# A change to a kernel

A Trainium2 kernel in Tile for eight cores. Each change is traced through the code before it is run; then its result is given, and at the end why.

## The inputs

From the reference program:

~~~python
kernel_name = 'mk_conv_attn_hybrid_d2_conv_nhwc384_0b9d5f'
~~~

The reference program's inputs, by name, type and shape, before any split over the cores:

~~~text
x: bfloat16 [8, 32, 32, 384]
L0_conv_qkv_w: bfloat16 [384, 1152]
L0_conv_qkv_b: bfloat16 [1152]
L0_conv_proj_w: bfloat16 [384, 384]
L0_conv_proj_b: bfloat16 [384]
L0_conv_rel_pos_h: bfloat16 [63, 64]
L0_conv_rel_pos_w: bfloat16 [63, 64]
L1_attn_Wq: bfloat16 [384, 384]
L1_attn_Wk: bfloat16 [384, 384]
L1_attn_Wv: bfloat16 [384, 384]
L1_attn_Wo: bfloat16 [384, 384]
L1_attn_bo: bfloat16 [384]
L1_ffn_c_fc_1: bfloat16 [1536, 32]
L1_ffn_c_fc_2: bfloat16 [1, 12]
L1_ffn_c_proj_1: bfloat16 [32, 1536]
L1_ffn_c_proj_2: bfloat16 [12, 1]
~~~

## The kernel

This version passes the check below. Parts that the changes do not touch are left out, as marked.

~~~python
import numpy as np
from contextlib import ExitStack
from concourse import bass, mybir
from concourse.kernels.custom_comms.operand import get_peer_info
from concourse.libnrt import ArmIdentity
BF = mybir.dt.bfloat16
F32 = mybir.dt.float32
ACT = mybir.ActivationFunctionType
ALU = mybir.AluOpType
ET = mybir.EngineType
T = 1024
C = 384
NS = 8
# ... lines 14 to 17 left out
class Sched:
# ... lines 19 to 26 left out
    def op(self, eng, fn, deps=(), acq=(), rel=(), t=0.0, tbl=None):
        o = dict(eng=eng, fn=fn, deps=[d for d in deps if d is not None], acq=acq, rel=rel, t=t, tbl=tbl,
                 i=len(self.ops), end=None)
        self.ops.append(o)
        for r in rel:
            self.nrel[r] = self.nrel.get(r, 0) + 1
        return o
    def run(self, window=60.0):
        free, table = {}, None
        todo = list(self.ops)
        while todo:
            cands = []
            for o in todo:
# ... lines 40 to 52 left out
                for e, d in o["eng"].items():
                    st = t
                    for p in o["deps"]:
                        st = max(st, p["end"] + (180 if p["on"] != e else (0 if e in ("PE", "ACT") else 60)))
                    st = max(st, free.get(e, 0.0))
# ... lines 58 to 65 left out
            lo = min(c[0] for c in cands)
# ... lines 67 to 84 left out
    def slot(self, key):
        return self.held[key][0][1]
def kernel(tc, ins, outs):
    nc = tc.nc
    out = outs[0]
    with ExitStack() as es:
# ... lines 91 to 97 left out
        x_sb = per.tile([128, NS, C], BF, name="x_sb")
# ... lines 99 to 101 left out
        qaug, kaug = aug[:, 0], aug[:, 1]
        misc = per.tile([128, 12288], BF, name="misc")
        xT = misc[:, 0:3072].rearrange("p (k t) -> p k t", k=3)
        xn1T = xT
        wqkv = misc[:, 3072:6528].rearrange("p (k n) -> p k n", k=3)
        fc1 = misc[:, 6528:6912].rearrange("p (f a) -> p f a", f=12)
        pj1 = misc[0:32, 6912:8448]
        gmat = misc[:, 8448:9600].rearrange("p (k n) -> p k n", k=3)
        evs = [aug[:, i].rearrange("p h t -> p (h t)").rearrange("p (r s f) -> p r s f", r=8, s=2) for i in range(2)]
        evs += [misc[:, i * 6144:(i + 1) * 6144].rearrange("p (r s f) -> p r s f", r=8, s=2) for i in range(2)]
        pT = [per.tile([128, NS, T], BF, name=f"pT{i}") for i in range(2)]
# ... lines 113 to 118 left out
        hTb = [per.tile([128, 12, 256], BF, name=f"hT{i}") for i in range(2)]
        obs = [per.tile([128, 2, C], BF, name=f"ob{i}") for i in range(4)]
        xv = ins["x"][:, :, :, :].rearrange("b h w c -> (b h w) c").rearrange("(s p) c -> p s c", p=128)
        ident = cst.tile([128, 128], BF, name="ident")
# ... lines 123 to 173 left out
        es.enter_context(tc.manual_schedule(engines={ET.PE, ET.Activation, ET.DVE, ET.Pool}))
# ... lines 175 to 181 left out
        shift = cst.tile([128, 1], F32, name="shift")
        nc.gpsimd.memset(shift[:], -40.0)
        ones = cst.tile([128, 1], BF, name="ones")
        nc.gpsimd.memset(ones[:], 1.0)
        flall = cst.tile([1, 8, 16], F32, name="flall")
# ... lines 187 to 189 left out
        cmask = cst.tile([128, 128], BF, name="cmask")
# ... lines 191 to 193 left out
        nc.scalar.activation(out=dummy[:], in_=mhalf[:, 0:1], func=ACT.Exp)
        def build(safe):
            S = Sched({"S": 2, "g": 4, "pT": 2, "p1": 4, "aT": 4, "xn": 3, "ty": 2, "to": 2, "hT": 2})
            ccs = ExitStack()
            op = S.op
            G = lambda key: [("g", key)]
            PT = {}
            def ps(kind, key, shape, dt):
                i = S.slot(key)
                shp = [128, 1024] if kind == "S" else [128, 512]
                t = psp.tile(shape, dt, name=f"{kind}{i}", tag=f"{kind}{i}")
                PT[key] = t
                return t
            def eng(e):
                return {"DVE": nc.vector, "Pool": nc.gpsimd}[e]
            def copy(e, o, i):
                if e == "ACT":
                    nc.scalar.copy(out=o, in_=i)
                else:
                    eng(e).tensor_copy(out=o, in_=i)
            def small(name, shape, dt=F32):
# ... lines 215 to 224 stand in the diff
                        pt = ps("g", key, [128, 512], BF)
                        for j in range(4):
# ... lines 227 to 245 stand in the diff
                def f(e):
                    pt = ps("S", name, [128, 1024], F32)
                    for j in range(n):
                        nc.tensor.matmul(pt[:, 0:cols], lhsT=xT[:, 0, 0:128], rhs=xT[:, 0, 0:cols], start=True, stop=True)
# ... lines 250 to 258 stand in the diff
                    for n, (k, q) in enumerate(mms):
                        nc.tensor.matmul(gst[:, m, :], lhsT=gmat[:, k, m * 128:(m + 1) * 128], rhs=q[:, k, :],
                                         start=(n == 0), stop=(n == len(mms) - 1))
            gst_ = op({"PE": 350}, f_gst, deps=[agg], acq=G("gst"))
            gs = small("gs", [128, 3])
            gv = small("gv", [128, 3])
# ... lines 265 to 275 stand in the diff
                   deps=[a])
            warmup("warm1", 4, 512, [gst_])
            for hf in range(2):
                for k in range(3):
                    def f(e, k=k, hf=hf):
# ... lines 281 to 287 stand in the diff
            rt = []
            for i in () if safe else range(2):
                def f(e, i=i):
                    pt = ps("g", ("rt", i), [128, 64], BF)
                    nc.tensor.transpose(pt[:, 0:63], relhw[:, i, :, :].rearrange("p a c -> p (a c)"), ident[0:63, 0:63])
                a = op({"PE": 60}, f, acq=G(("rt", i)), t=6500.0)
                rt.append(op({"ACT": 110}, lambda e, i=i: copy(e, relT[:, i, :], PT["rt", i][:, 0:63]),
                             deps=[a], rel=[("rt", i)]))
            def f_bq(e):
                nc.gpsimd.tensor_copy(out=bqk[:], in_=qkb[:, 0:2, :])
                nc.gpsimd.tensor_scalar(out=bqk[:, 1, :], in0=bqk[:, 1, :], scalar1=SCALE, scalar2=None, op0=ALU.mult)
            bq = None if safe else op({"Pool": 300}, f_bq, t=7000.0)
            QE = {}
            def qk0(hp, w, hf):
                fs = slice(hf * 512, (hf + 1) * 512)
                key = ("qk", hp, w, hf)
                def f(e):
                    p = ps("g", key, [128, 512], F32)
                    for k in range(3):
                        nc.tensor.matmul(p[:], lhsT=wqkv[:, k, w * C + hp * 128:w * C + (hp + 1) * 128],
                                         rhs=xT[:, k, fs], start=(k == 0), stop=(k == 2))
                a = op({"PE": 800}, f, deps=nh(hf), acq=G(key))
                dst = qaug if w == 0 else kaug
                sc = 1.0 if w == 0 else SCALE
                def g(e):
                    for par in range(2):
                        rr = slice(64 * par, 64 * par + 64)
                        o, i, b = dst[rr, 2 * hp + par, fs], PT[key][rr], bqk[rr, w, hp:hp + 1]
                        if e == "ACT":
                            nc.scalar.activation(out=o, in_=i, func=ACT.Identity, bias=b, scale=sc)
                        else:
                            nc.vector.tensor_scalar(out=o, in0=i, scalar1=sc, scalar2=b, op0=ALU.mult, op1=ALU.add)
                opts = {"DVE": 1316, "ACT": 1142} if hp == 0 else {"DVE": 1316}
                QE[hp, w, hf] = op(opts, g, deps=[a, bq], rel=[key])
            RE = {}
            def rel0(hp, hf, mid=None):
                keys = [("rel", hp, hf, par) for par in range(2)]
                prev, b0 = [], hf * 512
                for half in range(2):
                    def f(e, half=half):
                        if half == 0:
                            for k in keys:
                                ps("g", k, [128, 512], F32)
                        for i in range(16):
                            for par in range(2):
                                rows = slice(64 * par, 64 * par + 64)
                                q = qaug[rows, 2 * hp + par, :]
                                p0 = 64 * (1 - par)
                                t = PT[keys[par]]
                                if i % 2 == 0:
                                    h = 8 * half + i // 2
                                    cs = slice(h * 32, h * 32 + 32)
                                    nc.tensor.matmul(t[p0:p0 + 32, cs], lhsT=relT[rows, 0, hf * 16 + h:hf * 16 + h + 32],
                                                     rhs=q[:, b0 + h * 32:b0 + h * 32 + 32])
                                w = 16 * half + i
                                nc.tensor.matmul(t[p0 + 32:p0 + 64, bass.ds(w, 16, step=32)],
                                                 lhsT=relT[rows, 1, w:w + 32], rhs=q[:, bass.ds(b0 + w, 16, step=32)])
# ... lines 345 to 355 left out
            VE = {}
            def v0(s):
                key = ("v0", s)
                def f(e):
                    p = ps("g", key, [128, C], F32)
                    for k in range(3):
                        nc.tensor.matmul(p[:], lhsT=xT[:, k, s * 128:(s + 1) * 128], rhs=wqkv[:, k, 2 * C:],
                                         start=(k == 0), stop=(k == 2))
                a = op({"PE": 600}, f, deps=nh(s // 4), acq=G(key))
                VE[s] = op({"DVE": 469}, lambda e: nc.vector.tensor_tensor(
                    out=vaug[:, s, :, 0:64], in0=PT[key][:].rearrange("p (h d) -> p h d", h=NH),
                    in1=vb[:].rearrange("p (h d) -> p h d", h=NH), op=ALU.add), deps=[a], rel=[key])
            EX = {}
            def s0(h, kt):
                key = ("s0", h, kt)
                def f(e):
                    p = ps("S", key, [128, T], F32)
                    for hf in range(2):
                        nc.tensor.matmul(p[:, hf * 512:(hf + 1) * 512], lhsT=kaug[:, h, kt * 128:(kt + 1) * 128],
                                         rhs=qaug[:, h, hf * 512:(hf + 1) * 512], start=True, stop=True)
                deps = [QE[h // 2, w, hf] for w in range(2) for hf in range(2)] + [RE[h, hf] for hf in range(2)]
                a = op({"PE": 540}, f, deps=deps, acq=[("S", key)])
                EX[h, kt] = op({"ACT": 920}, lambda e: nc.scalar.activation(
                    out=pT[S.slot(("pT", h))][:, kt, :], in_=PT[key][:], func=ACT.Exp,
                    bias=shift[:, 0:1]), deps=[a, EX.get((h, 0))],
                    acq=[("pT", ("pT", h))] if kt == 0 else (), rel=[key], tbl="exp")
            NM = [0]
            def pack(src, n, scale, prev, first, dst, slotkey, key):
# ... lines 384 to 387 left out
                def fmax(e):
                    nc.vector.reduce_max(out=nm, in_=PT[key][:, 0:n * 128], axis=mybir.AxisListType.X)
                    nc.vector.tensor_scalar(out=nm, in0=nm, scalar1=-scale, scalar2=None, op0=ALU.mult)
                a = op({"DVE": 1300}, fmax, deps=prev)
                def fexp(e):
                    p = hTb[S.slot(pk_)][:].rearrange("p a b -> p (a b)")
                    nc.scalar.activation(out=p[:, 0:n * 128], in_=PT[key][:, 0:n * 128], func=ACT.Exp, bias=nm,
                                         scale=scale)
                a = op({"ACT": 920}, fexp, deps=[a], acq=[("hT", pk_)], rel=[key], tbl="exp")
                kg = [("pk", key, q) for q in range((n + 3) // 4)]
                def ftr(e):
                    p = hTb[S.slot(pk_)][:].rearrange("p a b -> p (a b)")
                    for q, k_ in enumerate(kg):
                        pt = ps("g", k_, [128, 512], BF)
                        for i in range(4 * q, min(n, 4 * q + 4)):
                            nc.tensor.transpose(pt[:, (i % 4) * 128:(i % 4 + 1) * 128], p[:, i * 128:(i + 1) * 128],
                                                ident[:])
                a = op({"PE": 600}, ftr, deps=[a], acq=[("g", k_) for k_ in kg], rel=[pk_])
                def fcp(e):
# ... lines 407 to 412 stand in the diff
                    p = ps("S", key, [128, T], F32)
                    for hf in range(2):
                        nc.tensor.matmul(p[:, hf * 512:(hf + 1) * 512], lhsT=qaug[:, h, s * 128:(s + 1) * 128],
                                         rhs=kaug[:, h, hf * 512:(hf + 1) * 512], start=True, stop=True)
                deps = [QE[h // 2, w, hf] for w in range(2) for hf in range(2)] + [RE[h, hf] for hf in range(2)]
                a = op({"PE": 540}, f, deps=deps, acq=[("S", key)])
                EX[h, s] = pack(None, NS, 1.0, [a], EX.get((h, 0)),
                                lambda kt: pT[S.slot(("pT", h))][:, kt, s * 128:(s + 1) * 128],
                                ("pT", ("pT", h)), key)
            PN = {}
            def pv0(h, s):
                g, j = divmod(s, 4)
                key = ("po", h, g)
                def f(e):
                    if j == 0:
                        ps("g", key, [128, 4, 65], F32)
                    pt = pT[S.slot(("pT", h))]
# ... lines 430 to 436 stand in the diff
                    def n(e):
                        po = PT[key]
                        rz = rbuf[:, 0, g * 4:(g + 1) * 4, h:h + 1]
                        nc.vector.reciprocal(rz, po[:, :, 64:65])
# ... lines 441 to 447 stand in the diff
                if safe:
                    return
# ... lines 450 to 459 stand in the diff
                        for i in range(12):
                            nc.tensor.transpose(pt[:, i * 32:(i + 1) * 32], pj1[:, i * 128:(i + 1) * 128], ident[0:32, 0:32])
                    o = lambda: pj1T[:].rearrange("p a b -> p (a b)")
# ... lines 463 to 478 stand in the diff
                        pv0(h - 1, kt)
                    if par == 0 and hp < 2 and kt in (1, 3, 5, 7):
                        qk0(hp + 1, *divmod((kt - 1) // 2, 2))
                    if par == 1 and hp < 2 and kt in (0, 3):
                        rel0(hp + 1, kt // 3)
                    if h == 4 and kt % 2 == 0:
                        prep(kt // 2)
                    if h == 2:
                        X1[kt] = op({"Pool": 864}, lambda e, s=kt: nc.gpsimd.tensor_tensor(
                            out=x1[:, s, :], in0=x_sb[:, s, :], in1=pb[:], op=ALU.add), t=15000.0)
            for s in range(NS):
                pv0(NH - 1, s)
            def tpose(src, deps, name, dst=None, dkeys=()):
                key = ("t", name)
                def f(e):
                    pt = ps("g", key, [128, 3, 128], BF)
                    for k in range(3):
                        nc.tensor.transpose(pt[:, k, :], src(k), ident[:])
                a = op({"PE": 230}, f, deps=deps, acq=G(key), rel=dkeys)
                return op({"ACT": 371, "DVE": 280}, lambda e: copy(e, dst(), PT[key][:]), deps=[a], rel=[key],
                          acq=[("aT", ("aT", name))] if dst is None else ())
            def tao(s, deps, name):
                key, k2 = ("t", name), ("aT", name)
                def f(e):
                    pt = ps("g", key, [128, 3, 128], BF)
                    for k in range(3):
                        nc.tensor.transpose(pt[:, k, :], ao[:, s, k * 128:(k + 1) * 128], ident[:])
                a = op({"PE": 230}, f, deps=deps, acq=G(key))
                return op({"ACT": 371, "DVE": 280}, lambda e: copy(e, aTb[S.slot(k2)][:], PT[key][:]), deps=[a],
                          acq=[("aT", k2)], rel=[key])
            def proj(s, wt, deps, name):
                key, k2 = ("pj", name), ("aT", name)
                def f(e):
                    p = ps("g", key, [128, C], F32)
                    for k in range(3):
                        nc.tensor.matmul(p[:], lhsT=aTb[S.slot(k2)][:, k, :], rhs=wt[:, k, :], start=(k == 0), stop=(k == 2))
                a = op({"PE": 600}, f, deps=deps, acq=G(key), rel=[k2])
                return op({"DVE": 469}, lambda e: nc.vector.tensor_tensor(
                    out=x1[:, s, :], in0=PT[key][:], in1=x1[:, s, :], op=ALU.add), deps=[a], rel=[key])
            def ln_stats(s, dep, name):
                mvs, stt, rs = small("mv" + name, [128, 2]), small("st" + name, [128, 6]), small("rs" + name, [128, 1])
                def f(e):
                    nc.vector.bn_stats(out=stt[:], in_=x1[:, s, :])
                    nc.vector.bn_aggr(out=mvs[:], in_=stt[:])
# ... lines 523 to 527 left out
            TX, QK, V1, BO = {}, {}, {}, {}
            def a_unit(s):
# ... lines 530 to 532 left out
                mvs, rs, b, c = ln_stats(s, a, f"1_{s}")
                k2 = ("xn", s)
                def f(e):
                    nc.vector.tensor_scalar(out=xnb[S.slot(k2)][:], in0=x1[:, s, :], scalar1=mvs[:, 0:1],
                                            scalar2=rs[:, 0:1], op0=ALU.subtract, op1=ALU.mult)
                d = op({"DVE": 400}, f, deps=[c], acq=[("xn", k2)])
                BO[s] = op({"Pool": 864}, lambda e: nc.gpsimd.tensor_tensor(out=x1[:, s, :], in0=x1[:, s, :], in1=bo1[:],
                                                                          op=ALU.add), deps=[d])
                key = ("tx", s)
                def f2(e):
                    pt = ps("g", key, [128, 3, 128], BF)
# ... lines 544 to 552 left out
                    def f(e, hp=hp, key=key):
                        p = ps("g", key, [128, 2, 256], F32)
                        for w, wt in enumerate((wq1, wk1)):
                            for k in range(3):
                                nc.tensor.matmul(p[:, w, :], lhsT=wt[:, k, hp * 128:(hp + 1) * 128], rhs=xn1T[:, k, ts],
                                                 start=(k == 0), stop=(k == 2))
# ... lines 559 to 563 left out
                    def f(e, s=s, key=key):
                        p = ps("g", key, [128, C], F32)
                        for k in range(3):
                            nc.tensor.matmul(p[:], lhsT=xn1T[:, k, s * 128:(s + 1) * 128], rhs=wv1[:, k, :],
                                             start=(k == 0), stop=(k == 2))
# ... lines 569 to 573 left out
            def attn1(c, hp):
# ... lines 575 to 583 left out
                            def f(e, s=s, par=par, key=key):
                                p = ps("S", key, [128, T], F32)
                                pr = slice(64 * par, 64 * par + 64)
                                w = (s + 1) * 128
                                for b in range(0, w, 512):
                                    e_ = min(w, b + 512)
                                    dg = e_ == w
                                    nc.tensor.matmul(p[:, b:e_], lhsT=qk1[pr, hp, 0, s * 128:(s + 1) * 128],
                                                     rhs=qk1[pr, hp, 1, b:e_], start=True, stop=not dg)
                                    if dg:
                                        nc.tensor.matmul(p[:, w - 128:w], lhsT=ident[:], rhs=cmask[:], start=False,
                                                         stop=True)
# ... lines 596 to 600 left out
                for j in () if safe else range(c + 1):
# ... lines 602 to 604 left out
                    def f(e, j=j, key=key, last=last):
                        p = ps("S", key, [128, 2, 512], F32)
                        for i in range(2):
                            kt = 2 * j + i
                            n, q0 = (128, c * 256 + 128) if last and i == 1 else (256, c * 256)
                            for par in range(2):
                                pr = slice(64 * par, 64 * par + 64)
                                nc.tensor.matmul(p[:, par, i * 256:i * 256 + n],
                                                 lhsT=qk1[pr, hp, 1, kt * 128:(kt + 1) * 128],
                                                 rhs=qk1[pr, hp, 0, q0:q0 + n], start=True, stop=True)
# ... lines 615 to 625 left out
                def fp(e, first, lo, hi):
                    if first:
                        ps("g", key, [128, 2, 2, 65], F32)
                    po, pt = PT[key], p1[S.slot(pk)]
# ... lines 630 to 638 left out
                if c:
                    a = op({"PE": 34 * 8 * c}, lambda e: fp(e, True, 0, 2 * c), deps=(exs if safe else exs[:-1]) + vd, acq=G(key))
                    a = op({"PE": 204}, lambda e: fp(e, False, 2 * c, nk), deps=[a, m], rel=[pk])
                else:
                    a = op({"PE": 204}, lambda e: fp(e, True, 0, nk), deps=[m] + exs + vd, acq=G(key), rel=[pk])
                EXL[c, hp] = exs[-1]
                def fn(e):
                    po = PT[key]
                    rz = rbuf[:, 1, 2 * c:2 * c + 2, 2 * hp:2 * hp + 2]
                    nc.vector.reciprocal(rz, po[:, :, :, 64])
                    nc.vector.tensor_tensor(
                        out=ao[:, 2 * c:2 * c + 2, hp * 128:(hp + 1) * 128].rearrange("p s (a d) -> p s a d", a=2),
                        in0=po[:, :, :, 0:64], in1=rz.unsqueeze(3).to_broadcast([128, 2, 2, 64]), op=ALU.mult)
                N1[c, hp] = op({"DVE": 560}, fn, deps=[a], rel=[key])
            c2s = small("c2s", [128, 1])
            wok = small("wok", [128, 3, 32], BF)
            wokf = small("wokf", [128, 3, 32])
            YP = {}
            def wk(k):
                if safe:
                    return
                ky = ("ty", "w", k)
                a = op({"Pool": 864}, lambda e: nc.gpsimd.tensor_tensor(
                    out=tyb[S.slot(ky)][:], in0=wo1[:, k, :].rearrange("p (a b) -> p a b", b=12),
                    in1=c2[:].unsqueeze(1).to_broadcast([128, 32, 12]), op=ALU.mult), acq=[("ty", ky)], t=30000.0)
                a = op({"DVE": 469}, lambda e: nc.vector.reduce_sum(
                    out=wokf[:, k, :], in_=tyb[S.slot(ky)][:], axis=mybir.AxisListType.X), deps=[a], rel=[ky])
                YP["w", k] = op({"Pool": 150}, lambda e: nc.gpsimd.tensor_copy(out=wok[:, k, :], in_=wokf[:, k, :]), deps=[a])
            def y_pre(s):
                ky = ("ty", s)
                y = small(f"y{s}", [128, 32])
                ym = op({"Pool": 864, "DVE": 469}, lambda e: eng(e).tensor_tensor(
                    out=tyb[S.slot(ky)][:], in0=x1[:, s, :].rearrange("p (a b) -> p a b", b=12),
                    in1=c2[:].unsqueeze(1).to_broadcast([128, 32, 12]), op=ALU.mult), deps=[BO[s]], acq=[("ty", ky)])
                YP[s] = op({"DVE": 469}, lambda e: nc.vector.reduce_sum(out=y[:], in_=tyb[S.slot(ky)][:],
                                                                     axis=mybir.AxisListType.X), deps=[ym], rel=[ky])
                YP["t", s] = y
            C2S = None if safe else op({"DVE": 90}, lambda e: nc.vector.reduce_sum(out=c2s[:], in_=c2[:], axis=mybir.AxisListType.X), t=16000.0)
            ov = out.rearrange("r h w c -> r (h w) c")
# ... lines 678 to 683 stand in the diff
                    a = tao(s, [N1[c, hp] for hp in range(3)], f"d{s}")
                    key, k2 = ("pj", f"d{s}"), ("aT", f"d{s}")
                    kq = ("yq", s)
                    y, mc = YP["t", s], small(f"mc{s}", [128, 1])
                    def f(e, key=key, kq=kq, k2=k2):
                        p = ps("g", key, [128, C], F32)
                        q = ps("g", kq, [128, 32], F32)
                        for k in range(3):
                            nc.tensor.matmul(p[:], lhsT=aTb[S.slot(k2)][:, k, :], rhs=wo1[:, k, :],
                                             start=(k == 0), stop=(k == 2))
                        for k in range(3):
                            nc.tensor.matmul(q[:], lhsT=aTb[S.slot(k2)][:, k, :], rhs=wok[:, k, :],
                                             start=(k == 0), stop=(k == 2))
                    a = op({"PE": 680}, f, deps=[a, BO[s]] + [YP.get(("w", k)) for k in range(3)], acq=[("g", key), ("g", kq)],
                           rel=[k2])
                    yq = op({"DVE": 110}, lambda e, y=y, kq=kq: nc.vector.tensor_tensor(
                        out=y[:], in0=PT[kq][:], in1=y[:], op=ALU.add), deps=[a, YP[s]], rel=[kq])
# ... lines 701 to 719 stand in the diff
                hs = []
                for g in range(3):
                    key = ("h", c, g)
# ... lines 723 to 730 stand in the diff
                fin = []
                for i in range(2):
                    s = 2 * c + i
                    key, kt_ = ("z", s), ("to", s)
                    z = small(f"z{s}", [128, 32])
                    def f(e, i=i, key=key):
                        pz = ps("g", key, [128, 32], F32)
                        for q in range(12):
                            nc.tensor.matmul(pz[:], lhsT=hTb[S.slot(kh)][:, q, i * 128:(i + 1) * 128], rhs=pj1T[:, q, :],
                                             start=(q == 0), stop=(q == 11))
                    a = op({"PE": 310}, f, deps=hs, acq=G(key), rel=[kh])
                    a = op({"DVE": 100, "ACT": 90}, lambda e, z=z, key=key: copy(e, z[:], PT[key][:]), deps=[a], rel=[key])
                    a = op({"Pool": 864, "DVE": 469}, lambda e, z=z, kt_=kt_: eng(e).tensor_tensor(
                        out=tob[S.slot(kt_)][:], in0=z[:].unsqueeze(2).to_broadcast([128, 32, 12]),
                        in1=p2[:].unsqueeze(1).to_broadcast([128, 32, 12]), op=ALU.mult), deps=[a], acq=[("to", kt_)])
                    fin.append(op({"Pool": 864, "DVE": 469}, lambda e, s=s, i=i, kt_=kt_: eng(e).tensor_tensor(
                        out=obs[c][:, i, :], in0=tob[S.slot(kt_)][:].rearrange("p a b -> p (a b)"), in1=x1[:, s, :],
                        op=ALU.add), deps=[a], rel=[kt_]))
# ... lines 749 to 756 stand in the diff
                        rank = arm.logical % 8
                        base = arm.logical - rank
                        if rank:
                            to = get_peer_info(arm.pa, PA[base])
                            cc.remote_dma(ev[:, rank], obs[c][:], remote_sem=recv, pid=to.peer_pid,
                                          routing_id=to.peer_routing_id, dma_engine_mask=to.peer_dma_mask)
                        else:
                            total = sum(get_peer_info(PA[base + q], arm.pa).peer_dma_mask.bit_count()
                                        for q in range(1, 8))
                            if c == FIRST:
                                cc.wait_entry_barrier(synchronizes=[ev])
                            cc.wait_inc(recv, total, acquire=[ev])
                    for i in range(2):
                        r0 = c * 256 + i * 128
                        nc.sync.dma_start(out=ov[0, r0:r0 + 128, :], in_=obs[c][:, i, :])
                        for lo, hi in ((1, 4), (4, 8)):
                            nc.sync.dma_start(
                                out=ov[lo:hi, r0:r0 + 128, :].rearrange("r p c -> p r c"),
                                in_=ev[:, lo:hi, i, :])
                SENT.append(op({"Pool": 100}, f, deps=fin))
                FINS.extend(fin)
            for k in range(3):
                wk(k)
            for i in range(4):
                S.preheld("p1", i, ("pT", 4 + i // 2))
            for c in range(4):
                a_unit(2 * c)
                a_unit(2 * c + 1)
                qkv1(c)
                for hp in range(3):
# ... lines 787 to 792 stand in the diff
                fl = small("fl", [128, 2, 96])
                flr, flb = small("flr", [128, 1]), small("flb", [128, 1], BF)
                def f(e):
                    rb = rbuf[:].rearrange("p a s h -> p (a s h)")
                    nc.vector.tensor_scalar(out=fl[:, 0, :], in0=rb, scalar1=1e-30, scalar2=None, op0=ALU.is_ge)
                    nc.vector.scalar_tensor_tensor(out=fl[:, 1, :], in0=rb, scalar=1e25, in1=fl[:, 0, :], op0=ALU.is_le,
                                                   op1=ALU.mult)
                    nc.vector.tensor_reduce(out=flr[:], in_=fl[:, 1, :], axis=mybir.AxisListType.X, op=ALU.min)
                    nc.vector.tensor_copy(out=flb[:], in_=flr[:])
                a = op({"DVE": 800}, f, deps=[N1[c, hp] for c in range(4) for hp in range(3)])
                def f(e):
                    p = ps("g", "flag", [1, 1], F32)
                    nc.tensor.matmul(p[:], lhsT=flb[:], rhs=ones[:], start=True, stop=True)
                a = op({"PE": 60}, f, deps=[a], acq=G("flag"))
                a = op({"DVE": 80}, lambda e: nc.vector.tensor_scalar(
                    out=flg[:], in0=PT["flag"][:].to_broadcast([1, 16]), scalar1=1.0, scalar2=None, op0=ALU.mult),
                    deps=[a], rel=["flag"])
                def f(e):
                    inc = CC[0].remote_dma_broadcast_einops(flall[:], flg[:], remote_sem=CC[0].sems[4],
                                                            repeat="R p f -> S p R f")
                    CC[0].wait_inc(CC[0].sems[4], inc, acquire=[flall[:]])
                a = op({"Pool": 110}, f, deps=[a] + SENT[:1])
                def f(e):
                    flm = small("flm", [1, 1])
                    nc.vector.tensor_reduce(out=flm[:], in_=flall[:, :, 0], axis=mybir.AxisListType.X, op=ALU.min)
                    nc.vector.tensor_scalar(out=flm[:], in0=flm[:], scalar1=127.5, scalar2=None, op0=ALU.is_lt)
                    nc.vector.tensor_copy(out=flgi[:], in_=flm[:])
                op({"DVE": 400}, f, deps=[a] + FINS, t=0.0)
            S.run()
            ccs.close()
        build(False)
        bad = nc.values_load(flgi[0:1, 0:1], min_val=0, max_val=1)
        with tc.If(bad == 1):
            nc.sync.dma_start(out=gmat[:], in_=cgm.rearrange("(k p) n -> p k n", p=128))
            nc.sync.dma_start(out=wqkv[:], in_=wv_)
            for par in range(2):
                rows = slice(64, 128) if par == 0 else slice(0, 64)
                nc.sync.dma_start(out=kv[rows, :, par, :], in_=coh[:, :].unsqueeze(1).to_broadcast([64, 3, T]))
            build(True)
~~~

## The check

Each version is built for the chip and then run in the instruction-level simulator with its race detector on. The run must end, and the outputs must be finite and agree with the reference within bounds. A version can fail by a data race, a semaphore race, a deadlock, NaN or inf, wrong values, a read of memory that it has not written, or a refusal by the build. The simulator fills memory that was never written with NaN and refuses most reads of bytes that still belong to an earlier tile. Tile gives a tile its slot at its first write; tiles of one tag take their slots in the order in which the code first writes them, while other ready work may be reordered; a deadlock over slots is found when the kernel is built. The race detector takes semaphore waits and drains, with what follows from them, as order. Queue order serves between TensorE's matmuls and transposes, except in the row-tile case below; on another engine it does not order a compute instruction's write after an earlier compute instruction's read, whatever the distance. It also counts as data races, when nothing orders them, two engines on one PSUM bank and 32-partition quadrant, reads included; two matmuls from different row tiles of one tiling mode into one bank and quadrant; and two Pool instructions in which different Q7 cores both read or both write the same 16 partitions, the cores being counted from each operand's start partition. A wait on an engine's compute instruction covers its earlier compute instructions. Most reads of SBUF or PSUM bytes last written under another tensor's name are refused, padding included.

## Change 1, to the kernel above

~~~diff
--- before.py
+++ after.py
@@ -215,10 +215,23 @@
                 if name not in cache:
                     cache[name] = cst.tile(shape, dt, name=name)
                 return cache[name]
-            st = small("st", [128, 3, 2, 6])
-            nrm = {}
-            bns = []
+            xsum = []
+            def gram(hf):
+                def f(e):
+                    if hf == 0:
+                        ps("g", "gram", [128, 3, 129], F32)
+                    g = PT["gram"]
+                    for s in range(4 * hf, 4 * hf + 4):
+                        for k in range(3):
+                            xs = x_sb[:, s, k * 128:(k + 1) * 128]
+                            nc.tensor.matmul(g[:, k, 0:128], lhsT=xs, rhs=xs, start=(s == 0 and k == 0), stop=False)
+                            nc.tensor.matmul(g[:, k, 128:129], lhsT=xs, rhs=ones[:], start=False,
+                                             stop=(s == 7 and k == 2))
+                xsum.append(op({"PE": 1500}, f, deps=xsum[-1:], acq=G("gram") if hf == 0 else (),
+                               t=3400.0 + 1100 * hf))
+            nrm, xe = {}, {}
             for hf in range(2):
+                gram(hf)
                 for k in range(3):
                     key = ("tr", k, hf)
                     def f(e, k=k, hf=hf, key=key):
@@ -227,19 +240,20 @@
                             s = hf * 4 + j
                             nc.tensor.transpose(pt[:, j * 128:(j + 1) * 128], x_sb[:, s, k * 128:(k + 1) * 128], ident[:])
                     a = op({"PE": 430}, f, acq=G(key), t=3400.0 + 1100 * hf)
-                    b = op({"ACT": 478}, lambda e, k=k, hf=hf, key=key: copy(e, xT[:, k, hf * 512:(hf + 1) * 512], PT[key][:]),
+                    xe[k, hf] = op({"ACT": 478}, lambda e, k=k, hf=hf, key=key: copy(e, xT[:, k, hf * 512:(hf + 1) * 512], PT[key][:]),
                            deps=[a], rel=[key])
-                    bns.append(op({"DVE": 602}, lambda e, k=k, hf=hf: nc.vector.bn_stats(
-                        out=st[:, k, hf, :], in_=xT[:, k, hf * 512:(hf + 1) * 512]), deps=[b]))
-            mvx = small("mvx", [128, 3, 3])
-            hi, lo = small("hi", [128, 3, 3], BF), small("lo", [128, 3, 3], BF)
+            mvx = small("mvx", [128, 3, 2])
+            hi, lo = small("hi", [128, 3, 2], BF), small("lo", [128, 3, 2], BF)
+            gscr = small("gscr", [128, 128], BF)
             def f_agg(e):
+                g = PT["gram"]
                 for k in range(3):
-                    nc.vector.bn_aggr(out=mvx[:, k, 0:2], in_=st[:, k, :, :].rearrange("p a b -> p (a b)"))
-                nc.vector.tensor_mul(mvx[:, :, 2], mvx[:, :, 0], mvx[:, :, 0])
+                    nc.vector.scalar_tensor_tensor(out=gscr[:], in0=g[:, k, 0:128], scalar=1.0, in1=ident[:],
+                                                   op0=ALU.mult, op1=ALU.mult, accum_out=mvx[:, k, 1:2])
+                nc.vector.tensor_copy(out=mvx[:, :, 0], in_=g[:, :, 128])
                 nc.vector.tensor_copy(out=hi[:], in_=mvx[:])
                 nc.vector.tensor_tensor(out=lo[:], in0=mvx[:], in1=hi[:], op=ALU.subtract)
-            agg = op({"DVE": 900}, f_agg, deps=bns)
+            agg = op({"DVE": 1200}, f_agg, deps=xsum[1:], rel=["gram"])
             def warmup(name, n, cols, deps):
                 if safe:
                     return None
@@ -250,9 +264,9 @@
                 a = op({"PE": n * cols / 1.2}, f, deps=deps, acq=[("S", name)])
                 op({"ACT": 70}, lambda e: nc.scalar.copy(out=dummy[:], in_=PT[name][:, 0:1]), deps=[a], rel=[name])
                 return a
-            w0 = warmup("warm0", 5, 512, bns[4:5])
+            w0 = None
             def f_gst(e):
-                gst = ps("g", "gst", [128, 3, 3], F32)
+                gst = ps("g", "gst", [128, 3, 2], F32)
                 for m in range(3):
                     ks = [k for k in range(3) if abs(k - m) < 2]
                     mms = [(k, q) for q in (hi, lo) for k in ks]
@@ -265,11 +279,10 @@
             gu = small("gu", [128, 3])
             def f_gs(e):
                 g = PT["gst"]
-                nc.vector.tensor_scalar(out=gs[:], in0=g[:, :, 0], scalar1=1.0 / 12, scalar2=None, op0=ALU.mult)
-                nc.vector.reduce_sum(out=gv[:], in_=g[:, :, 1:3], axis=mybir.AxisListType.X)
+                nc.vector.tensor_scalar(out=gs[:], in0=g[:, :, 0], scalar1=1.0 / (12 * T), scalar2=None, op0=ALU.mult)
                 nc.vector.tensor_mul(gu[:], gs[:], gs[:])
-                nc.vector.scalar_tensor_tensor(out=gv[:], in0=gv[:], scalar=1.0 / 12, in1=gu[:], op0=ALU.mult,
-                                               op1=ALU.subtract)
+                nc.vector.scalar_tensor_tensor(out=gv[:], in0=g[:, :, 1], scalar=1.0 / (12 * T), in1=gu[:],
+                                               op0=ALU.mult, op1=ALU.subtract)
                 nc.vector.tensor_scalar(out=gv[:], in0=gv[:], scalar1=0.0, scalar2=1e-5, op0=ALU.max, op1=ALU.add)
             a = op({"DVE": 700}, f_gs, deps=[gst_], rel=["gst"])
             a = op({"Pool": 824}, lambda e: nc.gpsimd.tensor_tensor(out=gv[:], in0=gv[:], in1=mhalf[:, 0:3], op=ALU.pow),
@@ -281,7 +294,7 @@
                         v = xT[:, k, hf * 512:(hf + 1) * 512]
                         eng(e).tensor_scalar(out=v, in0=v, scalar1=gs[:, k:k + 1], scalar2=gv[:, k:k + 1],
                                              op0=ALU.subtract, op1=ALU.mult)
-                    nrm[k, hf] = op({"DVE": 320}, f, deps=[a])
+                    nrm[k, hf] = op({"DVE": 320}, f, deps=[a, xe[k, hf]])
             nh = lambda hf: [nrm[k, hf] for k in range(3)]
             relT = small("relT", [128, 2, 63], BF)
             bqk = small("bqk", [128, 2, 3])
@@ -407,6 +420,21 @@
                     for i in range(n):
                         nc.vector.tensor_copy(out=dst(i), in_=PT[kg[i // 4]][:, (i % 4) * 128:(i % 4 + 1) * 128])
                 return op({"DVE": 150 * n}, fcp, deps=[a, first], acq=[slotkey] if first is None else (), rel=kg)
+            EH = {0: [], 1: []}
+            def s0_first(u):
+                hf, p2_ = divmod(u, 4)
+                key = ("s0", 0, u)
+                def f(e):
+                    p = ps("S", key, [128, T], F32)
+                    for i in range(2):
+                        kt = 2 * p2_ + i
+                        nc.tensor.matmul(p[:, i * 512:(i + 1) * 512], lhsT=kaug[:, 0, kt * 128:(kt + 1) * 128],
+                                         rhs=qaug[:, 0, hf * 512:(hf + 1) * 512], start=True, stop=True)
+                a = op({"PE": 540}, f, deps=[QE[0, 0, hf], RE[0, hf], QE[0, 1, p2_ // 2]], acq=[("S", key)])
+                EH[hf].append(op({"ACT": 920}, lambda e: nc.scalar.activation(
+                    out=pT[S.slot(("pT", 0))][:, 2 * p2_:2 * p2_ + 2, hf * 512:(hf + 1) * 512],
+                    in_=PT[key][:].rearrange("p (a b) -> p a b", a=2), func=ACT.Exp, bias=shift[:, 0:1]),
+                    deps=[a] + EH[0][:1], acq=[("pT", ("pT", 0))] if u == 0 else (), rel=[key], tbl="exp"))
             def s0_safe(h, s):
                 key = ("ss", h, s)
                 def f(e):
@@ -430,7 +458,7 @@
                     for kt in range(NS):
                         nc.tensor.matmul(PT[key][:, j, :], lhsT=pt[:, kt, s * 128:(s + 1) * 128], rhs=vaug[:, kt, h, :],
                                          start=(kt == 0), stop=(kt == NS - 1))
-                deps = [EX[h, kt] for kt in range(NS)] + [VE[i] for i in range(NS)] + ([PN[h, s - 1]] if j else [])
+                deps = (EH[g] if h == 0 and not safe else [EX[h, kt] for kt in range(NS)]) + [VE[i] for i in range(NS)] + ([PN[h, s - 1]] if j else [])
                 rel = [("pT", h)]
                 PN[h, s] = op({"PE": 270}, f, deps=deps, acq=G(key) if j == 0 else (), rel=rel)
                 if j == 3:
@@ -441,7 +469,7 @@
                         nc.vector.tensor_tensor(out=ao[:, g * 4:(g + 1) * 4, h * 64:(h + 1) * 64], in0=po[:, :, 0:64],
                                                 in1=rz.to_broadcast([128, 4, 64]), op=ALU.mult)
                     PN[h, "n", g] = op({"DVE": 560}, n, deps=[PN[h, s]], rel=[key])
-            fc1T = small("fc1T", [32, 12, 128], BF)
+            fc1T = small("fc1T", [128, 3, 128], BF)
             pj1T = small("pj1T", [128, 12, 32], BF)
             PREP = []
             def prep(g):
@@ -450,10 +478,9 @@
                 key = ("prep", g)
                 if g < 3:
                     def f(e):
-                        pt = ps("g", key, [32, 512], BF)
-                        for j in range(4):
-                            nc.tensor.transpose(pt[:, j * 128:(j + 1) * 128], fc1[:, g * 4 + j, :], ident[:])
-                    o = lambda: fc1T[:, g * 4:(g + 1) * 4, :].rearrange("p a b -> p (a b)")
+                        pt = ps("g", key, [128, 128], BF)
+                        nc.tensor.transpose(pt[:], fc1[:, g * 4:(g + 1) * 4, :].rearrange("p a b -> p (a b)"), ident[:])
+                    o = lambda: fc1T[:, g, :]
                 else:
                     def f(e):
                         pt = ps("g", key, [128, 12 * 32], BF)
@@ -463,16 +490,19 @@
                 a = op({"PE": 300}, f, acq=G(key), t=25000.0)
                 PREP.append(op({"DVE": 330}, lambda e: copy(e, o(), PT[key][:]), deps=[a], rel=[key]))
             qk0(0, 0, 0)
+            rel0(0, 0, lambda: qk0(0, 1, 0))
+            qk0(0, 1, 1)
             qk0(0, 0, 1)
-            rel0(0, 0, lambda: qk0(0, 1, 0))
-            v0(0)
-            rel0(0, 1, lambda: qk0(0, 1, 1))
+            rel0(0, 1, lambda: v0(0))
             v0(1)
             X1 = {}
             for h in range(NH):
                 hp, par = divmod(h, 2)
                 for kt in range(NS):
-                    (s0_safe if safe else s0)(h, kt)
+                    if h == 0 and not safe:
+                        s0_first(kt)
+                    else:
+                        (s0_safe if safe else s0)(h, kt)
                     if h == 0 and kt < 6:
                         v0(kt + 2)
                     if h > 0:
@@ -678,6 +708,9 @@
             CC, FIRST, SENT, FINS = [], 0, [], []
             PA = {ArmIdentity(k, n=128).logical: ArmIdentity(k, n=128).pa for k in range(128)}
             HD = lambda c: [EXL[2, 2]] if c < 2 else [EXL[3, 2]]
+            def opencc(e):
+                CC.append(ccs.enter_context(tc.collective(
+                    replica_groups=[list(range(8))], shared_outs=evs + [flall[:]], sems=5)))
             def ffn(c):
                 ybs, yops = [], []
                 for s in (2 * c, 2 * c + 1):
@@ -701,19 +734,20 @@
                     a = op({"DVE": 469}, lambda e, s=s, key=key: nc.vector.tensor_tensor(
                         out=x1[:, s, :], in0=PT[key][:], in1=x1[:, s, :], op=ALU.add), deps=[a, YP[s]], rel=[key])
                     mvs, rs, b, r_ = ln_stats(s, a, f"2_{s}")
-                    yb = small(f"yb{s}", [128, 32], BF)
+                    yb = small(f"yb{s}", [128, 4, 32], BF)
                     def f(e, y=y, mc=mc, rs=rs, yb=yb, mvs=mvs):
                         nc.vector.tensor_mul(mc[:], mvs[:, 0:1], c2s[:])
-                        nc.vector.tensor_scalar(out=yb[:], in0=y[:], scalar1=mc[:, 0:1], scalar2=rs[:, 0:1],
+                        nc.vector.tensor_scalar(out=yb[:], in0=y[:].unsqueeze(1).to_broadcast([128, 4, 32]),
+                                            scalar1=mc[:, 0:1], scalar2=rs[:, 0:1],
                                                 op0=ALU.subtract, op1=ALU.mult)
                     yops.append(op({"DVE": 340}, f, deps=[yq, r_, C2S]))
                     ybs.append(yb)
                 key = ("ty", "p", c)
-                yT = small(f"yT{c}", [32, 256], BF)
+                yT = small(f"yT{c}", [128, 256], BF)
                 def f(e, key=key):
-                    pt = ps("g", key, [32, 256], BF)
+                    pt = ps("g", key, [128, 256], BF)
                     for i in range(2):
-                        nc.tensor.transpose(pt[:, i * 128:(i + 1) * 128], ybs[i][:], ident[:])
+                        nc.tensor.transpose(pt[:, i * 128:(i + 1) * 128], ybs[i][:].rearrange("p a b -> p (a b)"), ident[:])
                 a = op({"PE": 140}, f, deps=yops, acq=G(key))
                 yt = op({"DVE": 200}, lambda e, key=key: copy(e, yT[:], PT[key][:]), deps=[a], rel=[key])
                 kh = ("hT", c)
@@ -723,8 +757,10 @@
                     def f(e, g=g, key=key):
                         ph = ps("S", key, [128, 4, 256], F32)
                         for j in range(4):
-                            nc.tensor.matmul(ph[:, j, :], lhsT=fc1T[:, g * 4 + j, :], rhs=yT[:], start=True, stop=True)
-                    a = op({"PE": 540}, f, deps=[yt] + PREP + HD(c), acq=[("S", key)])
+                            rr = slice(32 * j, 32 * j + 32)
+                            nc.tensor.matmul(ph[:, j, :], lhsT=fc1T[rr, g, :], rhs=yT[rr, :], start=True, stop=True,
+                                             tile_position=(32 * j, 0))
+                    a = op({"PE": 360}, f, deps=[yt] + PREP + HD(c), acq=[("S", key)])
                     hs.append(op({"ACT": 920}, lambda e, g=g, key=key: nc.scalar.activation(
                         out=hTb[S.slot(kh)][:, g * 4:(g + 1) * 4, :], in_=PT[key][:], func=ACT.Gelu), deps=[a] + hs[:1],
                         acq=[("hT", kh)] if g == 0 else (), rel=[key], tbl="gelu"))
@@ -749,8 +785,7 @@
                 def f(e):
                     ev = evs[c]
                     if not CC:
-                        CC.append(ccs.enter_context(tc.collective(
-                            replica_groups=[list(range(8))], shared_outs=evs + [flall[:]], sems=5)))
+                        opencc(e)
                     cc = CC[0]
                     recv = cc.sems[c]
                     for arm in tc.SwitchCoreId([ET.Pool], n=128):
@@ -787,6 +822,7 @@
                     attn1(c, hp)
                 for s in (2 * c, 2 * c + 1):
                     y_pre(s)
+            op({"Pool": 60}, opencc, deps=[QK[c, hp] for c in range(4) for hp in range(3)] + [V1[s] for s in range(NS)])
             for c in range(4):
                 ffn(c)
             if not safe:
~~~

### Trace

1. Hunks in order.
- Statistics: `bn_stats` on `xT` goes; `gram(hf)` accumulates x·xᵀ and column sums into a "g" tile, [128,3,129] fp32. `mvx`, `hi`, `lo` become [128,3,2]; `gscr` is new; `agg` releases "gram".
- `w0` becomes None; `gst` is [128,3,2]; `f_gs` rescales by 1/(12·T).
- `nrm` gains the dependency `xe[k, hf]`.
- `s0_first(u)`: head 0's scores by query half, "S" slots, `pT` slot.
- `pv0` takes `EH[g]` for head 0.
- `fc1T` goes from [32,12,128] to [128,3,128]; `prep` does one full transpose per g.
- The `qk0`/`rel0` calls are reordered; head 0 uses `s0_first`.
- `opencc` is split out and called by a new Pool op after `QK` and `V1`.
- `ffn`: `yb` is [128,4,32], `yT` is [128,256]; the first FFN matmul uses four row tiles with `tile_position=(32 * j, 0)`.

2. Gram bank. 3·129·4 = 1548 bytes, inside one 2048-byte bank. Does `start=False` on untouched columns accumulate stale data? The first matmul, s=0, k=0, has `start=True`. The Trainium skill's PSUM page says such a matmul clears the bits of the whole bank over the written quadrants, here all four. The s=0 matmuls into k=0 column 128, k=1 and k=2 therefore overwrite. At s=1 they add; at s=7, k=2 the last has `stop=True`. All use 128 rows, so there is one row tile. The slot is taken at hf=0 and released by `agg`, whose dependency `xsum[1:]` is the second half, itself chained on the first. Transposes use the other "g" slots. This closes.

3. `f_agg`. `in0=g[:, k, 0:128]` is the only PSUM tensor input and `ident` is in SBUF, which is legal for VectorE. Multiplying by the identity and accumulating yields the diagonal, the sum of squares, in `mvx[:, k, 1:2]`; `mvx[:, :, 0]` takes the three sums from column 128. Both columns are written before `hi` is copied. The old columns were mean, variance and mean², with a 1/12 scale. Sums over T=1024 with 1/(12·T) give the same mean and second moment, and `gu` is subtracted once. Arithmetic agrees.

4. `nrm` writes `xT` in place. Formerly the chain through `bns` implied the evacuation; now `deps=[a, xe[k, hf]]` names it directly. The gram matmuls read `x_sb`, not `xT`, so there is no early overwrite. `warmup` reads `xT` too, but warm1 depends on `gst_`, and with `w0 = None` the earlier one is gone. Does warm1 still find `xT` written? It reads k=0, columns 0:512, filled by the hf=0, k=0 copy. Is that copy emitted before warm1? `gst_` follows `agg`, which follows `xsum[1]` at t=4500 on PE, while the hf=0 transposes are available at t=3400. The scheduler lines that fix this are partly left out; the result goes only to `dummy`, and no failure follows from the printed lines.

5. `s0_first`. u=0: hf=0, p2_=0, kt 0 and 1, needing `QE[0,1,0]`. u=2: kt 4 and 5, `QE[0,1,1]`. u=5: hf=1, p2_=1, kt 2 and 3, `QE[0,1,0]`, with `QE[0,0,1]` and `RE[0,1]`. u=7: kt 6 and 7. All entries are created before the h loop: `qk0(0, 1, 0)` comes in as `mid`, the others are direct calls. Each matmul fills one bank of a two-bank "S" tile, 512 fp32. The eight exps cover `pT` fully: four kt pairs by two query halves. `pv0` at g=0 reads query columns 0 to 511, written by `EH[0]`; g=1 reads those of `EH[1]`. The slot is acquired at u=0 and every later exp depends on `EH[0][:1]`. It closes.

6. `prep`. `fc1[:, g*4:(g+1)*4, :]` is 4·32 = 128 columns, so the transpose is 128×128 and row 32j+a of `fc1T[:, g, :]` holds chunk g·4+j, index a. `fc1T` is written for g=0,1,2, and the FFN depends on `PREP`. `yb` is y replicated four times, so its transpose has the same 32 rows at partitions 0, 32, 64 and 96. Operands match: contraction over `rr` is the right one, and both operands start at 32j, as `tile_position` says.

7. FFN output. `ph = ps("S", key, [128, 4, 256], F32)` holds 1024 fp32 per partition, 4096 bytes, two banks. Each `ph[:, j, :]` is 1024 bytes:
- j=0: bytes 0–1023, first bank, row tile 0.
- j=1: bytes 1024–2047, first bank, row tile 32.
- j=2: second bank, row tile 64.
- j=3: second bank, row tile 96.

Each output spans all 128 partitions, so j=0 and j=1 share one bank in all four quadrants; likewise j=2 and j=3. Disjoint columns do not help: the skill's PSUM page says different row tiles may not access one bank at the same time, and that two row tiles of one tiling mode writing one bank and quadrant raise the collision error.

8. Does something order the pair? They sit in one `f`, issued back to back on PE, with no other engine's access in between and no semaphore. Row tiles run concurrently by the TensorE page, which gives starts about 4 ns apart. Tile gives two TensorE instructions queue order only, which does not suffice across row tiles. Before the change all four had rows 0:32, hence one row tile, and queue order served. The contrast is in `attn1`: its two row groups write `p[:, par, ...]` of [128,2,512], so each `par` has its own bank. The new layout puts two row tiles in each bank. This holds for every c and g.

9. `opencc`. `evs` alias `aug` and `misc`. The new op waits for all `QK` and `V1`, the last readers of `xn1T`; `if not CC` in the send covers the other case. `fc1` and `pj1` also lie in `misc`; their reads are PE transposes queued at head 4. What the collective's opening does to those bytes is not printed, and the verdict does not rest on it.

10. Weighing. Statistics, head 0 scores and the packed transposes trace correctly, and no operand is seen that the build must refuse. The FFN collision between j=0 and j=1, and between j=2 and j=3, is independent of schedule and occurs in the first `ffn(0)` group. The forecast is a data race: a PSUM bank conflict between matmuls of different row tiles.

Verdict before the run: it fails with a data race (chance of passing: 5 in 100).

### Result

The version failed with a data race.

~~~text
concourse.bass_interp.WorkerRaceCondition: Worker process crashed during simulation: 1 (exit code 1), 2 (exit code 1), 3 (exit code 1), 4 (exit code 1), 5 (exit code 1), 6 (exit code 1), 7 (exit code 1), 8 (exit code 1)
Worker 1 raised bass_rust.PsumBankConflict: PSUM bank conflict (core 0): PE WRITE(S1_2693) and the earlier PE WRITE(S1_2693) both use PSUM bank 6, partitions 0-31, and nothing orders them: the earlier instruction is PE instruction #3560 and engine PE is only synchronized with PE instructions through #3502. PSUM collision: two Tensor Engine matmuls from different row tiles (stationary operands at SBUF partitions 0 and 32, tiling mode 32x128) write the same PSUM bank quadrant (partitions 0-127 and 0-127) without ordering. The PE array runs different row tiles of one tiling mode concurrently; on  [cut]
Prior Instruction I-2694 :  PE Matmult out=[dt.float32@S1_2693_set:[[1024, 128], [1, 256]]] in=[dt.bfloat16@yT0_247_set:[[256, 32], [1, 256]], dt.bfloat16@fc1T_200_set:[[384, 32], [1, 128]]] start_tensor_calc=True stop_tensor_calc=True tile_size=(32, 128) tile_position=(0, 0) ldweights=False  layer=timed_kernel
Current Instruction I-2695 :  PE Matmult out=[dt.float32@S1_2693_set+256:[[1024, 128], [1, 256]]] in=[dt.bfloat16@yT0_247_set+8192:[[256, 32], [1, 256]], dt.bfloat16@fc1T_200_set+12288:[[384, 32], [1, 128]]] start_tensor_calc=True stop_tensor_calc=True tile_size=(32, 128) tile_position=(32, 0) ldweights=False  layer=timed_kernel
Prior Instruction Traceback:
File "kernel.py", line 859, in kernel
build(False)
File "kernel.py", line 857, in build
S.run()
File "kernel.py", line 77, in run
o["fn"](e)
File "kernel.py", line 761, in f
nc.tensor.matmul(ph[:, j, :], lhsT=fc1T[rr, g,
~~~

## Trying a fix

Steps 7 and 8 found this: in `ph`, here `S1_2693` in PSUM bank 6, I-2694 is j=0 at offset 0 with `tile_position` (0, 0), and I-2695 is j=1 at +256 with (32, 0). PE is synchronized with PE only through #3502, before #3560. A repair needs one row tile per bank, or a wait or an explicit drain between them.

~~~diff
--- before.py
+++ after.py
@@ -753,16 +753,17 @@
                 kh = ("hT", c)
                 hs = []
-                for g in range(3):
-                    key = ("h", c, g)
-                    def f(e, g=g, key=key):
+                for j in range(4):
+                    key = ("h", c, j)
+                    def f(e, j=j, key=key):
                         ph = ps("S", key, [128, 4, 256], F32)
-                        for j in range(4):
-                            rr = slice(32 * j, 32 * j + 32)
-                            nc.tensor.matmul(ph[:, j, :], lhsT=fc1T[rr, g, :], rhs=yT[rr, :], start=True, stop=True,
+                        rr = slice(32 * j, 32 * j + 32)
+                        for g in range(3):
+                            nc.tensor.matmul(ph[:, g, :], lhsT=fc1T[rr, g, :], rhs=yT[rr, :], start=True, stop=True,
                                              tile_position=(32 * j, 0))
                     a = op({"PE": 360}, f, deps=[yt] + PREP + HD(c), acq=[("S", key)])
-                    hs.append(op({"ACT": 920}, lambda e, g=g, key=key: nc.scalar.activation(
-                        out=hTb[S.slot(kh)][:, g * 4:(g + 1) * 4, :], in_=PT[key][:], func=ACT.Gelu), deps=[a] + hs[:1],
-                        acq=[("hT", kh)] if g == 0 else (), rel=[key], tbl="gelu"))
+                    hs.append(op({"ACT": 710}, lambda e, j=j, key=key: nc.scalar.activation(
+                        out=hTb[S.slot(kh)][:].rearrange("p (g j) t -> p g j t", j=4)[:, :, j, :],
+                        in_=PT[key][:, 0:3, :], func=ACT.Gelu), deps=[a] + hs[:1],
+                        acq=[("hT", kh)] if j == 0 else (), rel=[key], tbl="gelu"))
                 fin = []
                 for i in range(2):
~~~

Each S tile now takes one row tile's three chunks; neighbouring row tiles sit in different slots, and reuse of a slot waits for the Gelu that read it. The strided output still puts chunk 4g+j at position 4g+j for `pj1T`. New risks are a fourth S acquisition per `ffn` in the scheduler and the strided view. A fault hidden behind this one, likeliest in the earlier opening of the collective, weighs more. Chance of passing: 77 in 100.

The patched version passed the check.

The run confirms that one row tile per S tile satisfies the detector and that the strided Gelu output matches the reference; the patched version was not run on a chip. The patch cures the fault. It keeps the packing into row tiles and adds a fourth S tile and a fourth Gelu per `ffn`. "neighbouring row tiles sit in different slots" guesses at left-out slot choice; reuse is safe either way. `opencc` still lacks its own `if not CC`.

## Why change 1 failed

The rule that decides is that two matmuls from different row tiles of one tiling mode may write one PSUM bank and quadrant only with a wait or an explicit drain between them; queue order does not serve. It comes from the check's statement and the PSUM page of the Trainium skill. Before the change `fc1T` was `[32, 12, 128]` and `yT` `[32, 256]`, so one row tile served all four matmuls.

The hazard is real on the chip too: that page reports error 1004 at four or more fp32 columns per matmul; these have 256.

The trace in hindsight. Steps 7 and 8 decided it, and they hold. The run stopped at the pair j=0, j=1, so it did not test the pair j=2, j=3. The byte counts of steps 2 and 7, 1548, 1024 and 4096, recount correctly. Two side remarks are loose. Step 1's x·xᵀ should read xᵀ·x, since `lhsT=xs, rhs=xs` contracts over tokens and leaves a channel-by-channel product. In step 9, `if not CC` guards only the send: `opencc` has no test of its own, so if a send came first, the new Pool op would open a second collective. Step 4's emission order rested on left-out scheduler lines and step 9's opening of the collective on lines not printed; the patched version keeps both and meets the check. That the result of warm1 goes only to `dummy` would not have excused it: a plain matmul's read of memory that was not written, as here, fails the check wherever the result goes. It also keeps the gram statistics and head 0's scores of steps 2, 3 and 5, which met the check in the simulator together with the rest; no run tested them alone.

To carry over. When small-contraction matmuls are packed into row tiles with `tile_position`, work out the PSUM bank and the 32-partition quadrants of every output: matmuls of different row tiles of one tiling mode with no wait or explicit drain between them must not share a bank and quadrant, so outputs over all 128 partitions, as here, then need different banks, and disjoint columns or issue order on the same queue do not separate them.
